# A change to a kernel

A Trainium2 kernel in Tile for eight cores. Each change is traced through the code before it is run; then its result is given, and at the end why.

## The inputs

From the reference program:

~~~python
kernel_name = 'mk_prb_d1_jaxref_r8_40f6f4'
~~~

The reference program's inputs, by name, type and shape, before any split over the cores:

~~~text
L0_attn_x: bfloat16 [2, 1024, 256]
L0_attn_Wq: bfloat16 [256, 256]
L0_attn_Wk: bfloat16 [64, 256]
L0_attn_Wv: bfloat16 [64, 256]
L0_attn_Wo: bfloat16 [256, 256]
L0_ffn_router_w: bfloat16 [256, 8]
L0_ffn_shared_gate: bfloat16 [256, 256]
L0_ffn_shared_up: bfloat16 [256, 256]
L0_ffn_shared_down: bfloat16 [256, 256]
L0_ffn_w_gate: bfloat16 [8, 256, 128]
L0_ffn_w_up: bfloat16 [8, 256, 128]
L0_ffn_w_down: bfloat16 [8, 128, 256]
~~~

## The kernel

This version passes the check below.

~~~python
import math
from contextlib import ExitStack
import numpy as np
import concourse.bass as bass
from concourse import mybir
BF = mybir.dt.bfloat16
F32 = mybir.dt.float32
I32 = mybir.dt.int32
ACT = mybir.ActivationFunctionType
ALU = mybir.AluOpType
AX = mybir.AxisListType
SCALE = 1.0 / math.sqrt(8.0)
EPS = 1e-5
SHIFT2 = 3.2 * 3.2 / 8.0
NB = 2
SB = 3
FW = 264
VW = 72
MW = 64 + VW
ALL = [list(range(8))]
def input_shard_spec():
    return {"L0_attn_x": ("core_a", ("core_b", "hbm"), None)}
def rope_table():
    inv = 1.0 / 10000.0 ** (np.arange(0, 8, 2, dtype=np.float32) / 8)
    fr = np.outer(np.arange(1024, dtype=np.float32), inv).astype(np.float32)
    emb = np.concatenate([fr, fr], -1).astype(np.float64)
    sin = np.sin(emb)
    sin[:, 0:4] *= -1.0
    t = np.concatenate([np.cos(emb), sin], -1).astype(np.float32)
    return np.ascontiguousarray(t.reshape(8, 128, 16).transpose(1, 0, 2).reshape(128, 128))
def kernel(tc, ins, outs):
    nc = tc.nc
    out = outs[0]
    x = ins["L0_attn_x"]
    tab = nc.inline_tensor(rope_table(), name="rope_tab")
    quarter = nc.sync.partition_id() % 4
    with (
        tc.sbuf_pool(name="cst", bufs=1) as cp,
        tc.sbuf_pool(name="wrk", bufs=2) as wp,
        ExitStack() as pools,
        ExitStack() as stack,
    ):
        first = ExitStack()
        pp = first.enter_context(tc.psum_pool(name="pp", bufs=7))
        pz = first.enter_context(tc.psum_pool(name="pz", bufs=1))
        stack.enter_context(tc.manual_schedule())
        nc.scalar.preload_act_table_set("exp_and_others")
        wkv = cp.tile([128, 2, 128], BF, name="wkv")
        wq = cp.tile([128, 2, 256], BF, name="wq")
        nc.scalar.dma_start(out=wq[:], in_=ins["L0_attn_Wq"].rearrange("(c p) f -> p c f", p=128))
        nc.scalar.dma_start(out=wkv[:, 0, :], in_=ins["L0_attn_Wk"].rearrange("o (c f) -> (o c) f", c=2))
        xk = cp.tile([128, 2, 256], BF, name="xk")
        nc.sync.dma_start(out=xk[:], in_=x[0].rearrange("(t p) f -> p t f", p=128))
        cs = cp.tile([128, 2, 16], F32, name="cs")
        nc.sync.dma_start(out=cs[:].rearrange("p t f -> p (t f)"), in_=tab[:, bass.ds(quarter * 32, 32)])
        nc.sync.dma_start(out=wkv[:, 1, :], in_=ins["L0_attn_Wv"].rearrange("o (c f) -> (o c) f", c=2))
        wo = cp.tile([128, 2, 256], BF, name="wo")
        rw = cp.tile([128, 2, 8], BF, name="rw")
        wg = cp.tile([128, 8, 2, 128], BF, name="wg")
        wu = cp.tile([128, 8, 2, 128], BF, name="wu")
        wd = cp.tile([128, 8, 256], BF, name="wd")
        sg = cp.tile([128, 2, 256], BF, name="sg")
        su = cp.tile([128, 2, 256], BF, name="su")
        sd = cp.tile([128, 2, 256], BF, name="sd")
        for w, src in (
            (rw, ins["L0_ffn_router_w"].rearrange("(c p) e -> p c e", p=128)),
            (wo, ins["L0_attn_Wo"].rearrange("(c p) f -> p c f", p=128)),
            (sg, ins["L0_ffn_shared_gate"].rearrange("(p c) f -> p c f", c=2)),
            (su, ins["L0_ffn_shared_up"].rearrange("(p c) f -> p c f", c=2)),
            (wg, ins["L0_ffn_w_gate"].rearrange("e (p c) f -> p e c f", c=2)),
            (wu, ins["L0_ffn_w_up"].rearrange("e (p c) f -> p e c f", c=2)),
            (wd, ins["L0_ffn_w_down"].rearrange("e p f -> p e f")),
            (sd, ins["L0_ffn_shared_down"].rearrange("(c p) f -> p c f", p=128)),
        ):
            nc.sync.dma_start(out=w[:], in_=src)
        idb = cp.tile([128, 128], BF, name="idb")
        nc.gpsimd.memset(idb[:], 0.0)
        nc.gpsimd.affine_select(
            out=idb[:], in_=idb[:], compare_op=ALU.not_equal, fill=1.0, base=0, pattern=[[-1, 128]], channel_multiplier=1
        )
        wz = cp.tile([128, 512], BF, name="wz")
        nc.vector.memset(wz[:], 0.0)
        ones = cp.tile([128, 128], BF, name="ones")
        nc.vector.memset(ones[:], 1.0)
        power = cp.tile([128, 2], F32, name="power")
        nc.vector.memset(power[:, 0:1], -0.5)
        nc.vector.memset(power[:, 1:2], 0.5)
        Kp = cp.tile([128, 8, 2, 4, 32], BF, name="Kp")
        Qp = cp.tile([128, 2, 4, 2, 4, 32], BF, name="Qp")
        Va = cp.tile([128, 8 * VW + 32], BF, name="Va")
        Vv = Va[:, 0 : 8 * VW].rearrange("p (k v) -> p k v", v=VW)
        msg = cp.tile([128, 2, MW], BF, name="msg")
        gath = cp.tile([128, 8, 2, MW], BF, name="gath")
        others = {}
        for eng in (nc.vector, nc.gpsimd):
            p = eng.partition_id()
            others[eng] = [(p // 4) * 4 + (p + i) % 4 for i in range(1, 4)]
        nc.vector.memset(Kp[:].rearrange("p a b c d -> p (a b c d)"), 0.0)
        nc.vector.memset(Qp[:, 0].rearrange("p b c d e -> p (b c d e)"), 0.0)
        nc.vector.memset(Kp[:, :, :, :, 8:9].rearrange("p a b c d -> p (a b c) d"), -1.0)
        nc.gpsimd.memset(msg[:].rearrange("p k v -> p (k v)"), 1.0)
        nc.gpsimd.memset(Va[:, 8 * VW :], 0.0)
        fin = [cp.tile([128, 256], BF, name="fin0"), cp.tile([128, FW], BF, name="fin1")]
        nc.gpsimd.memset(fin[1][:, 256:FW], 0.0)
        WT = cp.tile([128, 2, 384], BF, name="WT")
        ws = cp.tile([128, 384], F32, name="ws")
        wj = cp.tile([128, 128], F32, name="wj")
        wsq = cp.tile([128, 1], F32, name="wsq")
        bm = cp.tile([128, 8], F32, name="bm")
        bmw = cp.tile([128, 8], BF, name="bmw")
        kss = cp.tile([128, 8], F32, name="kss")
        stats = cp.tile([128, 2, 6], F32, name="stats")
        mv = cp.tile([128, 2, 2], F32, name="mv")
        rstd = cp.tile([128, 2, 1], F32, name="rstd")
        negm = cp.tile([128, 2, 1], F32, name="negm")
        rst2 = cp.tile([128, 2, 1], F32, name="rst2")
        csr = cp.tile([128, 2, 16], F32, name="csr")
        xT = cp.tile([128, 2, 2, 128], BF, name="xT")
        KT = cp.tile([128, 8, 2, 128], BF, name="KT")
        QT = [[cp.tile([128, 4, 512], BF, name=f"QT{t}{h}") for h in range(2)] for t in range(2)]
        nc.gpsimd.memset(QT[0][0][:].rearrange("p g f -> p (g f)"), 0.0)
        def warm(w, n, cols=512):
            for _ in range(n):
                nc.tensor.matmul(w[:, 0:cols], lhsT=wz[:, 0:128], rhs=wz[:, 0:cols], start=True, stop=True)
        def rope(eng, dsts, src, c, tmp):
            shape = list(src.shape)
            cc = c[:, :, 0:8].unsqueeze(2).broadcast_to(shape)
            lo = c[:, :, 8:12].unsqueeze(2).broadcast_to(shape[:3] + [4])
            hi = c[:, :, 12:16].unsqueeze(2).broadcast_to(shape[:3] + [4])
            eng.tensor_tensor(tmp[0], src, cc, ALU.mult)
            eng.tensor_tensor(tmp[1][:, :, :, 0:4], src[:, :, :, 4:8], lo, ALU.mult)
            eng.tensor_tensor(tmp[1][:, :, :, 4:8], src[:, :, :, 0:4], hi, ALU.mult)
            for d in dsts:
                eng.tensor_tensor(d, tmp[0], tmp[1], ALU.add)
        own = [cp.tile([128, 384], F32, name=f"own{t}") for t in range(2)]
        def own_project(po, t, c0, c1):
            for ic in range(2):
                nc.tensor.matmul(po[:, 0 : c1 - c0], lhsT=xT[:, t, ic, :], rhs=WT[:, ic, c0:c1], start=ic == 0, stop=ic == 1)
        def own_center(po, o, t, c0, c1):
            nc.vector.scalar_tensor_tensor(own[t][:, c0:c1], ws[:, c0:c1], negm[:, t, :], po[:, c0 - o : c1 - o], ALU.mult, ALU.add)
        def k_slots(k0, n):
            return Kp[:, k0 : k0 + n].rearrange("p k h g s -> p k (h g) s")[:, :, :, 0:8]
        def k_rope(eng, t):
            tk = wp.tile([128, 2, 1, 8, 8], F32, name="tk")
            m = msg[:, t : t + 1, 0:64].rearrange("p k (j d) -> p k j d", d=8)
            s = own[t][:, 128:192].rearrange("p (k j d) -> p k j d", k=1, d=8)
            rope(eng, [k_slots(t, 1), m], s, csr[:, t : t + 1, :], [tk[:, 0], tk[:, 1]])
        def v_scale(t):
            v = msg[:, t, 64:MW].rearrange("p (j s) -> p j s", s=9)[:, :, 0:8]
            nc.vector.tensor_scalar(v, own[t][:, 192:256].rearrange("p (j d) -> p j d", d=8), rstd[:, t, :], None, ALU.mult)
        def k_transpose(pt, k0, n):
            for k in range(n):
                for h in range(2):
                    nc.tensor.transpose(pt[:, k, h, :], Kp[:, k0 + k, h].rearrange("p g s -> p (g s)"), idb[:])
        def k_trans(k0, n=2):
            pt = pm.tile([128, n, 2, 128], BF, name="ptk", tag="m")
            k_transpose(pt, k0, n)
            nc.vector.tensor_copy(KT[:, k0 : k0 + n].rearrange("p k h t -> p (k h t)"), pt[:].rearrange("p k h t -> p (k h t)"))
        def q_src(t, h):
            return own[t][:, h * 256 : h * 256 + 128]
        def q_dst(t, h):
            return Qp[:, t, :, h].rearrange("p r g s -> p g r s")
        def q_shift(t, h):
            sq = wp.tile([128, 16, 8], F32, name="sq")
            s3 = q_src(t, h).rearrange("p (h d) -> p h d", d=8)
            nc.vector.tensor_tensor(sq[:], s3, s3, ALU.mult)
            q2 = wp.tile([128, 16], F32, name="q2")
            nc.vector.tensor_reduce(q2[:], sq[:], AX.X, ALU.add)
            pr = wp.tile([128, 4, 4], F32, name="pr")
            nc.vector.tensor_tensor(
                pr[:], q2[:].rearrange("p (j r) -> p j r", r=4), kss[:, h * 4 : h * 4 + 4].unsqueeze(2).broadcast_to([128, 4, 4]), ALU.mult
            )
            nc.vector.tensor_scalar(pr[:], pr[:], rst2[:, t, :], None, ALU.mult)
            nc.gpsimd.tensor_tensor(q_dst(t, h)[:, :, :, 8], pr[:], power[:, 1:2].unsqueeze(1).broadcast_to([128, 4, 4]), ALU.pow)
        def q_rope(t, h):
            tq = wp.tile([128, 2, 4, 4, 8], F32, name="tq")
            c = csr[:, t : t + 1, :].broadcast_to([128, 4, 16])
            rope(nc.vector, [q_dst(t, h)[:, :, :, 0:8]], q_src(t, h).rearrange("p (j r d) -> p j r d", r=4, d=8), c, [tq[:, 0], tq[:, 1]])
        def q_trans(t, h):
            pt = pm.tile([128, 4, 128], BF, name="ptq", tag="m")
            for r in range(4):
                nc.tensor.transpose(pt[:, r, :], Qp[:, t, r, h].rearrange("p g s -> p (g s)"), idb[:])
            q = wp.tile([128, 4, 128], BF, name="qall")
            nc.vector.tensor_copy(q[:], pt[:])
            for g in range(4):
                gs = slice(32 * g, 32 * g + 32)
                nc.sync.dma_start(out=QT[t][h][gs, g, :], in_=q[gs].rearrange("p r q -> p (r q)"))
        Q0, K, V, Q1 = (0, 128), (128, 192), (192, 256), (256, 384)
        zt = pz.tile([128, 512], F32, name="zt")
        def bank(name, dtype=F32):
            return pp.tile([128, 512 if dtype == F32 else 1024], dtype, name=name, tag="b")
        def wq_copy(eng, oc, pt, o):
            eng(WT[:, :, oc * 256 : oc * 256 + 128], pt[:, o : o + 256].rearrange("p (c o) -> p c o", c=2))
        def wkv_copy(eng, n, pt, o):
            eng(WT[:, :, 128 + n * 64 : 192 + n * 64], pt[:, o : o + 128].rearrange("p (o c) -> p c o", c=2))
        def wq_transpose(oc, pt, o):
            for ic in range(2):
                nc.tensor.transpose(pt[:, o + ic * 128 : o + ic * 128 + 128], wq[:, oc, ic * 128 : ic * 128 + 128], idb[:])
        def w_sums(pt, c0, c1):
            for ic in range(2):
                nc.tensor.matmul(pt[:, 0 : c1 - c0], lhsT=ones[:], rhs=WT[:, ic, c0:c1], start=ic == 0, stop=ic == 1)
        pwk, pwq = bank("pwk", BF), bank("pwq", BF)
        px = [bank("px0", BF), bank("px1", BF)]
        pws = bank("pws")
        po = [bank("po0"), bank("po1")]
        warm(zt, 5)
        for ic in range(2):
            nc.tensor.transpose(px[0][:, ic * 128 : ic * 128 + 128], xk[:, 0, ic * 128 : ic * 128 + 128], idb[:])
        nc.vector.tensor_reduce(bm[:], idb[:].rearrange("p (g d) -> p g d", d=16), AX.X, ALU.add)
        nc.vector.bn_stats(stats[:, 0, :], xk[:, 0])
        nc.vector.bn_aggr(mv[:, 0, :], stats[:, 0, :])
        nc.scalar.copy(xT[:, 0].rearrange("p a b -> p (a b)"), px[0][:, 0:256])
        warm(zt, 1, 256)
        wq_transpose(0, pwq, 0)
        wq_copy(nc.vector.tensor_copy, 0, pwq, 0)
        warm(zt, 1, 256)
        nc.tensor.transpose(pwk[:, 0:128], wkv[:, 0, :], idb[:])
        wkv_copy(nc.scalar.copy, 0, pwk, 0)
        nc.scalar.activation(wj[:], wkv[:, 0, :], ACT.Square, accum_out=wsq[:])
        for ic in range(2):
            nc.tensor.transpose(px[1][:, ic * 128 : ic * 128 + 128], xk[:, 1, ic * 128 : ic * 128 + 128], idb[:])
        w_sums(pws, 0, 192)
        own_project(po[0], 0, 0, 192)
        nc.vector.bn_stats(stats[:, 1, :], xk[:, 1])
        nc.vector.bn_aggr(mv[:, 1, :], stats[:, 1, :])
        nc.vector.tensor_scalar(negm[:], mv[:, :, 0:1], -1.0, None, ALU.mult)
        nc.gpsimd.tensor_scalar(rstd[:], mv[:, :, 1:2], EPS, None, ALU.add)
        nc.gpsimd.tensor_tensor(rstd[:], rstd[:], power[:, 0:1].unsqueeze(1).broadcast_to([128, 2, 1]), ALU.pow)
        nc.scalar.copy(xT[:, 1].rearrange("p a b -> p (a b)"), px[1][:, 0:256])
        nc.vector.tensor_scalar(bmw[:], bm[:], wsq[:], None, ALU.mult)
        pwv = bank("pwv", BF)
        pws2 = bank("pws2")
        nc.tensor.transpose(pwv[:, 256:384], wkv[:, 1, :], idb[:])
        wq_transpose(1, pwv, 0)
        nc.tensor.matmul(pws2[:, 192:200], lhsT=ones[:], rhs=bmw[:], start=True, stop=True)
        nc.vector.tensor_copy(ws[:, 0:192], pws[:, 0:192])
        own_center(po[0], 0, 0, *Q0)
        own_center(po[0], 0, 0, *K)
        nc.vector.tensor_tensor(csr[:], cs[:], rstd[:].broadcast_to([128, 2, 16]), ALU.mult)
        k_rope(nc.gpsimd, 0)
        nc.vector.scalar_tensor_tensor(rst2[:], rstd[:], SHIFT2, rstd[:], ALU.mult, ALU.mult)
        nc.vector.tensor_copy(kss[:], pws2[:, 192:200])
        q_shift(0, 0)
        own_project(po[1], 1, 0, 192)
        own_center(po[1], 0, 1, *K)
        k_rope(nc.gpsimd, 1)
        wkv_copy(nc.scalar.copy, 1, pwv, 256)
        wq_copy(nc.scalar.copy, 1, pwv, 0)
        q_rope(0, 0)
        w_sums(pws2, 192, 384)
        pob = [bank("po0b"), bank("po1b")]
        for t in range(2):
            own_project(pob[t], t, 192, 384)
        warm(zt, 6, 256)
        pk0, pq = bank("pk0", BF), [bank("pqa", BF), bank("pqb", BF)]
        for h in range(2):
            nc.tensor.transpose(pk0[:, h * 128 : h * 128 + 128], Kp[:, 0, h].rearrange("p g s -> p (g s)"), idb[:])
        nc.scalar.copy(KT[:, 0].rearrange("p h t -> p (h t)"), pk0[:, 0:256])
        for b in range(2):
            for r in range(4):
                nc.tensor.transpose(pq[b][:, r * 128 : r * 128 + 128], Qp[:, 0, r, 0].rearrange("p g s -> p (g s)"), idb[:])
        nc.vector.tensor_copy(ws[:, 192:384], pws2[:, 0:192])
        for g in range(4):
            gs = slice(32 * g, 32 * g + 32)
            (nc.vector.tensor_copy if g % 2 == 0 else nc.scalar.copy)(QT[0][0][gs, g, :], pq[g % 2][gs, 0:512])
        for t in range(2):
            own_center(pob[t], 192, t, *V)
            v_scale(t)
        own_center(pob[0], 192, 0, *Q1)
        own_center(pob[1], 192, 1, *Q1)
        own_center(po[1], 0, 1, *Q0)
        first.close()
        psc = pools.enter_context(tc.psum_pool(name="psc", bufs=SB, reuse_waits="tile"))
        pacc = pools.enter_context(tc.psum_pool(name="pacc", bufs=1, reuse_waits="tile"))
        pm = pools.enter_context(tc.psum_pool(name="pm", bufs=1, reuse_waits="tile"))
        with tc.collective(replica_groups=ALL, shared_outs=[gath[:]], sems=1) as cc:
            (recv,) = cc.sems
            inc = cc.remote_dma_broadcast_einops(
                gath[:].rearrange("p r k f -> p r (k f)"), msg[:].rearrange("p k f -> p (k f)"), remote_sem=recv, repeat="R p f -> S p R f"
            )
            cc.wait_inc(recv, inc, acquire=[gath[:]])
        nc.gpsimd.tensor_copy(Vv[:, 0:2], msg[:, :, 64:MW])
        def clear():
            nc.gpsimd.memset(QT[0][1][:].rearrange("p g f -> p (g f)"), 0.0)
            nc.gpsimd.memset(Qp[:, 1].rearrange("p b c d e -> p (b c d e)"), 0.0)
            for h in range(2):
                nc.gpsimd.memset(QT[1][h][:].rearrange("p g f -> p (g f)"), 0.0)
        def unpack_k():
            for i, s in enumerate(others[nc.vector]):
                k0 = 2 + 2 * i
                src = gath[:, bass.ds(s, 1), :, 0:64].rearrange("p o k (j d) -> p (o k) j d", d=8)
                nc.vector.tensor_copy(k_slots(k0, 2), src)
        def unpack_v():
            for i, s in enumerate(others[nc.gpsimd]):
                k0 = 2 + 2 * i
                nc.gpsimd.tensor_copy(Vv[:, k0 : k0 + 2], gath[:, bass.ds(s, 1), :, 64:MW].rearrange("p o k f -> p (o k) f"))
        wsr = cp.tile([128, 8], F32, name="wsr")
        res = cp.tile([128, 2, 256], F32, name="res")
        xn = cp.tile([128, 2, 256], BF, name="xn")
        xnT = cp.tile([128, 2, 256], BF, name="xnT")
        comb = cp.tile([128, 2, 8], BF, name="comb")
        cb = cp.tile([128, 8, 256], BF, name="cb")
        hT = cp.tile([128, 10, 256], BF, name="hT")
        WoT = cp.tile([128, 2, 256], BF, name="WoT")
        def ffn_prep():
            for t in range(2):
                nc.vector.tensor_scalar(xn[:, t, :], xk[:, t, :], negm[:, t, :], rstd[:, t, :], ALU.add, ALU.mult)
            pt = pm.tile([128, 2, 2, 128], BF, name="ptx", tag="m")
            for ic in range(2):
                for t in range(2):
                    nc.tensor.transpose(pt[:, ic, t, :], xn[:, t].rearrange("p (f c) -> p c f", c=2)[:, ic, :], idb[:])
            nc.vector.tensor_copy(xnT[:].rearrange("p a b -> p (a b)"), pt[:].rearrange("p a b c -> p (a b c)"))
        def router():
            pr = pm.tile([128, 3, 8], F32, name="prt", tag="m")
            for ic in range(2):
                nc.tensor.matmul(pr[:, 2, :], lhsT=ones[:], rhs=rw[:, ic, :], start=ic == 0, stop=ic == 1)
            for t in range(2):
                for ic in range(2):
                    nc.tensor.matmul(pr[:, t, :], lhsT=xT[:, t, ic, :], rhs=rw[:, ic, :], start=ic == 0, stop=ic == 1)
            nc.vector.tensor_copy(wsr[:], pr[:, 2, :])
            lg = wp.tile([128, 2, 8], F32, name="lg")
            for t in range(2):
                nc.vector.scalar_tensor_tensor(lg[:, t], wsr[:], negm[:, t, :], pr[:, t, :], ALU.mult, ALU.add)
            nc.vector.tensor_tensor(lg[:], lg[:], rstd[:].broadcast_to([128, 2, 8]), ALU.mult)
            m8 = wp.tile([128, 2, 8], F32, name="m8")
            for t in range(2):
                nc.vector.max(m8[:, t], lg[:, t])
            dl = wp.tile([128, 2, 8], F32, name="dl")
            nc.vector.tensor_tensor(dl[:], lg[:], m8[:, :, 0:1].broadcast_to([128, 2, 8]), ALU.subtract)
            pe = wp.tile([128, 2, 8], F32, name="pe")
            nc.scalar.activation(pe[:], dl[:], ACT.Exp)
            mk = wp.tile([128, 2, 8], F32, name="mk")
            for t in range(2):
                nc.vector.tensor_scalar(mk[:, t], lg[:, t], m8[:, t, 1:2], 0.5, ALU.is_ge, ALU.mult)
            return pe, mk
        routed = []
        def router_b():
            pe, mk = routed.pop()
            sm = wp.tile([128, 2], F32, name="sm")
            nc.vector.tensor_reduce(sm[:], pe[:], AX.X, ALU.add)
            rs = wp.tile([128, 2], F32, name="rs")
            nc.vector.reciprocal(rs[:], sm[:])
            for t in range(2):
                nc.vector.scalar_tensor_tensor(comb[:, t, :], pe[:, t], rs[:, t : t + 1], mk[:, t], ALU.mult, ALU.mult)
        def ffn_comb(b0):
            pc = pm.tile([128, 2, 256], F32, name="pc", tag="m")
            for b in range(2):
                for t in range(2):
                    e = b0 + b
                    nc.tensor.matmul(
                        pc[:, b, t * 128 : t * 128 + 128], lhsT=comb[:, t, e : e + 1].broadcast_to([128, 128]), rhs=idb[:], start=True, stop=True
                    )
            nc.vector.tensor_copy(cb[:, b0 : b0 + 2], pc[:])
        def ffn_block(b):
            pg = pm.tile([128, 2, 256], F32, name="pg", tag="m")
            for n, (w, s) in enumerate(((wg, sg), (wu, su))):
                for ic in range(2):
                    l = w[:, b, ic, :] if b < 8 else s[:, ic, (b - 8) * 128 : (b - 8) * 128 + 128]
                    nc.tensor.matmul(pg[:, n, :], lhsT=l, rhs=xnT[:, ic, :], start=ic == 0, stop=ic == 1)
            th = wp.tile([128, 256], F32, name="th")
            nc.scalar.activation(th[:], pg[:, 0, :], ACT.Tanh, scale=0.5)
            a = wp.tile([128, 256], F32, name="ag")
            nc.vector.scalar_tensor_tensor(a[:], th[:], 1.0, pg[:, 0, :], ALU.add, ALU.mult)
            if b >= 8:
                nc.vector.scalar_tensor_tensor(hT[:, b, :], a[:], 0.5, pg[:, 1, :], ALU.mult, ALU.mult)
                return
            h = wp.tile([128, 256], F32, name="hh")
            nc.vector.tensor_tensor(h[:], a[:], pg[:, 1, :], ALU.mult)
            nc.gpsimd.tensor_tensor(hT[:, b, :], h[:], cb[:, b, :], ALU.mult)
        def ffn_down(t):
            py = pm.tile([128, 256], F32, name="py", tag="m")
            for b in range(10):
                w = wd[:, b, :] if b < 8 else sd[:, b - 8, :]
                nc.tensor.matmul(py[:], lhsT=hT[:, b, t * 128 : t * 128 + 128], rhs=w, start=b == 0, stop=b == 9)
            nc.vector.tensor_tensor(res[:, t, :], py[:], xk[:, t, :], ALU.add)
        def wo_prep():
            pt = pm.tile([128, 2, 2, 128], BF, name="ptw", tag="m")
            for fc in range(2):
                for oc in range(2):
                    nc.tensor.transpose(pt[:, fc, oc, :], wo[:, oc, fc * 128 : fc * 128 + 128], idb[:])
            nc.vector.tensor_copy(WoT[:].rearrange("p a b -> p (a b)"), pt[:].rearrange("p a b c -> p (a b c)"))
        units = [(0, 0), (0, 1), (1, 0), (1, 1)]
        aT = cp.tile([128, 2, 2, 128], BF, name="aT")
        good = cp.tile([128, 4, 16], BF, name="good")
        state = {}
        def finish_a(u, acc, last):
            ab = wp.tile([128, 4, 128], BF, name="ab")
            f = acc[:].rearrange("p (r q) -> p r q", r=4)
            nc.vector.tensor_copy(ab[:], f)
            state[u] = ab
        def finish_b(u, check):
            ab = state[u]
            pt = pm.tile([128, 4, 4, 32], BF, name="pta", tag="m")
            for r in range(4):
                nc.tensor.transpose(pt[:, r].rearrange("p g s -> p (g s)"), ab[:, r, :], idb[:])
            sums = wp.tile([128, 4, 4], F32, name="sums")
            nc.vector.tensor_copy(sums[:], pt[:, :, :, 8])
            rd = wp.tile([128, 4, 4], F32, name="rd")
            nc.vector.reciprocal(rd[:], sums[:])
            at = wp.tile([128, 4, 4, 8], BF, name="at")
            nc.vector.tensor_tensor(
                at[:].rearrange("p g r d -> p r g d"), pt[:, :, :, 0:8], rd[:].unsqueeze(3).broadcast_to([128, 4, 4, 8]), ALU.mult
            )
            state[u] = at
            if check:
                low = wp.tile([128, 16], F32, name="low")
                sf = sums[:].rearrange("p a b -> p (a b)")
                nc.gpsimd.tensor_scalar(low[:], sf, 1e-30, None, ALU.is_ge)
                high = wp.tile([128, 16], F32, name="high")
                nc.gpsimd.tensor_scalar(high[:], sf, 1e30, None, ALU.is_le)
                nc.gpsimd.tensor_tensor(good[:, u, :], low[:], high[:], ALU.mult)
        def finish_c(u):
            t, h = units[u]
            p2 = pm.tile([128, 128], BF, name="pta2", tag="m")
            nc.tensor.transpose(p2[:], state.pop(u)[:].rearrange("p g r d -> p (g r d)"), idb[:])
            nc.vector.tensor_copy(aT[:, t, h, :], p2[:])
        def flag():
            pf = pm.tile([128, 64], F32, name="pf", tag="m")
            nc.tensor.matmul(pf[:], lhsT=ones[:], rhs=good[:].rearrange("p a b -> p (a b)"), start=True, stop=True)
            gm = wp.tile([128, 1], F32, name="gm")
            nc.vector.tensor_reduce(gm[:], pf[:], AX.X, ALU.min)
            nc.vector.tensor_scalar(fin[1][:, 256:257], gm[:], 127.5, None, ALU.is_lt)
        def project(t):
            po = pm.tile([128, 256], F32, name="pop", tag="m")
            for h in range(2):
                nc.tensor.matmul(po[:], lhsT=aT[:, t, h, :], rhs=WoT[:, h, :], start=h == 0, stop=h == 1)
            nc.vector.tensor_tensor(fin[t][:, 0:256], po[:], res[:, t, :], ALU.add)
        def send(t, every):
            with tc.collective(replica_groups=ALL, shared_outs=[every[:]], sems=1) as cc:
                (recv,) = cc.sems
                inc = cc.remote_dma_broadcast_einops(every[:], fin[t][:], remote_sem=recv, repeat="R p f -> S p R f")
                cc.wait_inc(recv, inc, acquire=[every[:]])
            o = out[:, :, :].flatten().rearrange("(r t p f) -> t p r f", t=2, p=128, f=256)[t]
            for b in range(2):
                (nc.sync if b == 0 or t == 0 else nc.scalar).dma_start(out=o[:, 4 * b : 4 * b + 4], in_=every[:, 4 * b : 4 * b + 4, 0:256])
        def attention(extra):
            acc = {}
            pbuf = {}
            def chunk(m, i, hooks):
                u, kt = divmod(m, 8)
                t, h = units[u]
                s = psc.tile([128, NB, 512], F32, name="s", tag="sc")
                for n in range(2):
                    g = 2 * i + n
                    nc.tensor.matmul(
                        s[:, n, :],
                        lhsT=KT[:, kt, h, :],
                        rhs=QT[t][h][:, g, :],
                        start=True,
                        stop=True,
                    )
                for f in hooks:
                    f()
                p = wp.tile([128, NB, 512], BF, name="pexp", bufs=6)
                nc.scalar.activation(p[:].rearrange("p a b -> p (a b)"), s[:].rearrange("p a b -> p (a b)"), ACT.Exp, scale=SCALE)
                pbuf[m, i] = p
            def pv(m):
                u, kt = divmod(m, 8)
                t, h = units[u]
                if kt == 0:
                    acc[u] = pacc.tile([128, 512], F32, name="acc", tag="acc")
                for g in range(4):
                    c = kt * VW + (4 * h + g) * 9
                    nc.tensor.matmul(
                        acc[u][32 * g : 32 * g + 32, :],
                        lhsT=Va[:, c : c + 32],
                        rhs=pbuf[m, g // 2][:, g % 2, :],
                        start=kt == 0,
                        stop=kt == 7,
                        tile_position=(0, 32 * g),
                    )
                if kt == 7:
                    finish_a(u, acc.pop(u), u == 3)
            for m in range(32):
                for i, pos in enumerate("ab"):
                    chunk(m, i, extra.get((m, pos + "0"), ()))
                    for f in extra.get((m, pos), ()):
                        f()
                if m:
                    pv(m - 1)
            pv(31)
        every = [cp.tile([128, 8, 256], BF, name="every0"), cp.tile([128, 8, FW], BF, name="every1")]
        extra = {}
        def add(m, pos, *fs):
            extra.setdefault((m, pos), []).extend(fs)
        def each(f, *args):
            return [lambda a=a: f(*a) for a in args]
        k_trans(1, 1)
        add(0, "a", unpack_k, unpack_v, clear)
        add(1, "a", *each(k_trans, (2,)))
        add(1, "b", *each(k_trans, (4,)))
        add(2, "a", *each(k_trans, (6,)))
        add(2, "b", *each(q_shift, (0, 1)))
        add(3, "a", *each(q_rope, (0, 1)))
        add(3, "b", *each(q_shift, (1, 0), (1, 1)))
        add(4, "a", *each(q_trans, (0, 1)))
        add(4, "b", ffn_prep)
        add(5, "a", wo_prep)
        add(5, "b", lambda: routed.append(router()))
        add(6, "a", router_b)
        add(6, "b", *each(q_rope, (1, 0)))
        add(7, "a", *each(ffn_comb, (0,)))
        add(7, "b", *each(ffn_comb, (2,)))
        add(8, "a", *each(ffn_comb, (4,)))
        add(8, "b", *each(ffn_comb, (6,)))
        for i, m in enumerate((6, 9, 11, 13, 15, 17, 19, 21, 23, 25)):
            add(m, "a0", *each(ffn_block, ((i + 8) % 10,)))
        add(10, "a", *each(finish_b, (0, True)))
        add(10, "b", *each(q_rope, (1, 1)))
        add(12, "a", *each(finish_c, (0,)))
        add(12, "b", *each(q_trans, (1, 0)))
        add(14, "a", *each(q_trans, (1, 1)))
        add(18, "a", *each(finish_b, (1, True)))
        add(20, "a", *each(finish_c, (1,)))
        add(26, "a", *each(finish_b, (2, True)))
        add(26, "b", *each(ffn_down, (0,)))
        add(27, "a", *each(finish_c, (2,)))
        add(27, "b", *each(ffn_down, (1,)))
        add(28, "b", *each(project, (0,)), *each(send, (0, every[0])))
        attention(extra)
        finish_b(3, True)
        finish_c(3)
        project(1)
        flag()
        send(1, every[1])
        stack.close()
        bad = cp.tile([1, 1], I32, name="bad")
        nc.vector.tensor_reduce(bad[:], every[1][0:1, :, 256:257], AX.XY, ALU.max)
        redo = nc.values_load(bad[0:1, 0:1], min_val=0, max_val=1)
        with tc.If(redo > 0):
            for t in range(2):
                for h in range(2):
                    for g in range(4):
                        for r in range(4):
                            s = psc.tile([128, NB, 512], F32, name="smax", tag="sc")
                            for n in range(2):
                                nc.tensor.matmul(
                                    s[:, n, :],
                                    lhsT=QT[t][h][32 * g : 32 * g + 8, g, r * 128 : r * 128 + 128],
                                    rhs=KT[32 * g : 32 * g + 8, 4 * n : 4 * n + 4, h, :],
                                    start=True,
                                    stop=True,
                                )
                            nc.vector.tensor_reduce(Qp[:, t, r, h, g, 8:9], s[:, 0:2].rearrange("p a b -> p (a b)"), AX.X, ALU.max)
                for h in range(2):
                    q_trans(t, h)
            redo_extra = {}
            for u in range(3):
                redo_extra[8 * u + 9, "b"] = [lambda u=u: (finish_b(u, False), finish_c(u))]
            attention(redo_extra)
            finish_b(3, False)
            finish_c(3)
            for t in range(2):
                project(t)
                send(t, every[t])
~~~

## The check

Each version is built for the chip and then run in the instruction-level simulator with its race detector on. The run must end, and the outputs must be finite and agree with the reference within bounds. A version can fail by a data race, a semaphore race, a deadlock, NaN or inf, wrong values, a read of memory that it has not written, or a refusal by the build. The simulator fills memory that was never written with NaN and refuses most reads of bytes that still belong to an earlier tile. Tile gives a tile its slot at its first write; tiles of one tag take their slots in the order in which the code first writes them, while other ready work may be reordered; a deadlock over slots is found when the kernel is built. The race detector takes semaphore waits and drains, with what follows from them, as order. Queue order serves between TensorE's matmuls and transposes, except in the row-tile case below; on another engine it does not order a compute instruction's write after an earlier compute instruction's read, whatever the distance. It also counts as data races, when nothing orders them, two engines on one PSUM bank and 32-partition quadrant, reads included; two matmuls from different row tiles of one tiling mode into one bank and quadrant; and two Pool instructions in which different Q7 cores both read or both write the same 16 partitions, the cores being counted from each operand's start partition. A wait on an engine's compute instruction covers its earlier compute instructions. Most reads of SBUF or PSUM bytes last written under another tensor's name are refused, padding included.

## Change 1, to the kernel above

~~~diff
--- before.py
+++ after.py
@@ -44,11 +44,11 @@
         pp = first.enter_context(tc.psum_pool(name="pp", bufs=7))
         pz = first.enter_context(tc.psum_pool(name="pz", bufs=1))
         stack.enter_context(tc.manual_schedule())
-        nc.scalar.preload_act_table_set("exp_and_others")
         wkv = cp.tile([128, 2, 128], BF, name="wkv")
         wq = cp.tile([128, 2, 256], BF, name="wq")
         nc.scalar.dma_start(out=wq[:], in_=ins["L0_attn_Wq"].rearrange("(c p) f -> p c f", p=128))
         nc.scalar.dma_start(out=wkv[:, 0, :], in_=ins["L0_attn_Wk"].rearrange("o (c f) -> (o c) f", c=2))
+        nc.scalar.preload_act_table_set("exp_and_others")
         xk = cp.tile([128, 2, 256], BF, name="xk")
         nc.sync.dma_start(out=xk[:], in_=x[0].rearrange("(t p) f -> p t f", p=128))
         cs = cp.tile([128, 2, 16], F32, name="cs")
@@ -91,10 +91,6 @@
         Vv = Va[:, 0 : 8 * VW].rearrange("p (k v) -> p k v", v=VW)
         msg = cp.tile([128, 2, MW], BF, name="msg")
         gath = cp.tile([128, 8, 2, MW], BF, name="gath")
-        others = {}
-        for eng in (nc.vector, nc.gpsimd):
-            p = eng.partition_id()
-            others[eng] = [(p // 4) * 4 + (p + i) % 4 for i in range(1, 4)]
         nc.vector.memset(Kp[:].rearrange("p a b c d -> p (a b c d)"), 0.0)
         nc.vector.memset(Qp[:, 0].rearrange("p b c d e -> p (b c d e)"), 0.0)
         nc.vector.memset(Kp[:, :, :, :, 8:9].rearrange("p a b c d -> p (a b c) d"), -1.0)
@@ -103,18 +99,17 @@
         fin = [cp.tile([128, 256], BF, name="fin0"), cp.tile([128, FW], BF, name="fin1")]
         nc.gpsimd.memset(fin[1][:, 256:FW], 0.0)
         WT = cp.tile([128, 2, 384], BF, name="WT")
-        ws = cp.tile([128, 384], F32, name="ws")
         wj = cp.tile([128, 128], F32, name="wj")
         wsq = cp.tile([128, 1], F32, name="wsq")
         bm = cp.tile([128, 8], F32, name="bm")
         bmw = cp.tile([128, 8], BF, name="bmw")
-        kss = cp.tile([128, 8], F32, name="kss")
+        kss = cp.tile([128, 2, 8], F32, name="kss")
         stats = cp.tile([128, 2, 6], F32, name="stats")
         mv = cp.tile([128, 2, 2], F32, name="mv")
         rstd = cp.tile([128, 2, 1], F32, name="rstd")
-        negm = cp.tile([128, 2, 1], F32, name="negm")
         rst2 = cp.tile([128, 2, 1], F32, name="rst2")
         csr = cp.tile([128, 2, 16], F32, name="csr")
+        xc = cp.tile([128, 2, 256], BF, name="xc")
         xT = cp.tile([128, 2, 2, 128], BF, name="xT")
         KT = cp.tile([128, 8, 2, 128], BF, name="KT")
         QT = [[cp.tile([128, 4, 512], BF, name=f"QT{t}{h}") for h in range(2)] for t in range(2)]
@@ -122,7 +117,7 @@
         def warm(w, n, cols=512):
             for _ in range(n):
                 nc.tensor.matmul(w[:, 0:cols], lhsT=wz[:, 0:128], rhs=wz[:, 0:cols], start=True, stop=True)
-        def rope(eng, dsts, src, c, tmp):
+        def rope(eng, dsts, src, c, tmp, between=()):
             shape = list(src.shape)
             cc = c[:, :, 0:8].unsqueeze(2).broadcast_to(shape)
             lo = c[:, :, 8:12].unsqueeze(2).broadcast_to(shape[:3] + [4])
@@ -130,24 +125,22 @@
             eng.tensor_tensor(tmp[0], src, cc, ALU.mult)
             eng.tensor_tensor(tmp[1][:, :, :, 0:4], src[:, :, :, 4:8], lo, ALU.mult)
             eng.tensor_tensor(tmp[1][:, :, :, 4:8], src[:, :, :, 0:4], hi, ALU.mult)
-            for d in dsts:
+            for i, d in enumerate(dsts):
+                if i:
+                    for f in between:
+                        f()
                 eng.tensor_tensor(d, tmp[0], tmp[1], ALU.add)
-        own = [cp.tile([128, 384], F32, name=f"own{t}") for t in range(2)]
+        ownk = cp.tile([128, 2, 64], F32, name="ownk")
+        ownq = cp.tile([128, 3, 128], F32, name="ownq")
         def own_project(po, t, c0, c1):
             for ic in range(2):
-                nc.tensor.matmul(po[:, 0 : c1 - c0], lhsT=xT[:, t, ic, :], rhs=WT[:, ic, c0:c1], start=ic == 0, stop=ic == 1)
-        def own_center(po, o, t, c0, c1):
-            nc.vector.scalar_tensor_tensor(own[t][:, c0:c1], ws[:, c0:c1], negm[:, t, :], po[:, c0 - o : c1 - o], ALU.mult, ALU.add)
+                nc.tensor.matmul(po, lhsT=xT[:, t, ic, :], rhs=WT[:, ic, c0:c1], start=ic == 0, stop=ic == 1)
         def k_slots(k0, n):
             return Kp[:, k0 : k0 + n].rearrange("p k h g s -> p k (h g) s")[:, :, :, 0:8]
-        def k_rope(eng, t):
+        def k_rope(t, between=()):
             tk = wp.tile([128, 2, 1, 8, 8], F32, name="tk")
             m = msg[:, t : t + 1, 0:64].rearrange("p k (j d) -> p k j d", d=8)
-            s = own[t][:, 128:192].rearrange("p (k j d) -> p k j d", k=1, d=8)
-            rope(eng, [k_slots(t, 1), m], s, csr[:, t : t + 1, :], [tk[:, 0], tk[:, 1]])
-        def v_scale(t):
-            v = msg[:, t, 64:MW].rearrange("p (j s) -> p j s", s=9)[:, :, 0:8]
-            nc.vector.tensor_scalar(v, own[t][:, 192:256].rearrange("p (j d) -> p j d", d=8), rstd[:, t, :], None, ALU.mult)
+            rope(nc.gpsimd, [k_slots(t, 1), m], ownk[:, t : t + 1, :].rearrange("p k (j d) -> p k j d", d=8), csr[:, t : t + 1, :], [tk[:, 0], tk[:, 1]], between)
         def k_transpose(pt, k0, n):
             for k in range(n):
                 for h in range(2):
@@ -156,22 +149,37 @@
             pt = pm.tile([128, n, 2, 128], BF, name="ptk", tag="m")
             k_transpose(pt, k0, n)
             nc.vector.tensor_copy(KT[:, k0 : k0 + n].rearrange("p k h t -> p (k h t)"), pt[:].rearrange("p k h t -> p (k h t)"))
+        poq = {}
         def q_src(t, h):
-            return own[t][:, h * 256 : h * 256 + 128]
+            return poq[t, h] if (t, h) in poq else ownq[:, 2 * t + h - 1, :]
+        def q_project():
+            pt = pm.tile([128, 3, 128], F32, name="pq3", tag="m")
+            for n in range(3):
+                t, h = divmod(n + 1, 2)
+                own_project(pt[:, n, :], t, 256 * h, 256 * h + 128)
+            nc.vector.tensor_copy(ownq[:], pt[:])
+        def wq1_prep():
+            pt = pm.tile([128, 256], BF, name="pw1", tag="m")
+            wq_transpose(1, pt, 0)
+            wq_copy(nc.vector.tensor_copy, 1, pt, 0)
         def q_dst(t, h):
             return Qp[:, t, :, h].rearrange("p r g s -> p g r s")
-        def q_shift(t, h):
-            sq = wp.tile([128, 16, 8], F32, name="sq")
-            s3 = q_src(t, h).rearrange("p (h d) -> p h d", d=8)
-            nc.vector.tensor_tensor(sq[:], s3, s3, ALU.mult)
+        def q_norm(t, h, sq=None):
+            if sq is None:
+                sq = wp.tile([128, 16, 8], F32, name="sq")
+                s3 = q_src(t, h).rearrange("p (h d) -> p h d", d=8)
+                nc.vector.tensor_tensor(sq[:], s3, s3, ALU.mult)
             q2 = wp.tile([128, 16], F32, name="q2")
             nc.vector.tensor_reduce(q2[:], sq[:], AX.X, ALU.add)
             pr = wp.tile([128, 4, 4], F32, name="pr")
             nc.vector.tensor_tensor(
-                pr[:], q2[:].rearrange("p (j r) -> p j r", r=4), kss[:, h * 4 : h * 4 + 4].unsqueeze(2).broadcast_to([128, 4, 4]), ALU.mult
+                pr[:], q2[:].rearrange("p (j r) -> p j r", r=4), kss[:, t, h * 4 : h * 4 + 4].unsqueeze(2).broadcast_to([128, 4, 4]), ALU.mult
             )
-            nc.vector.tensor_scalar(pr[:], pr[:], rst2[:, t, :], None, ALU.mult)
+            return pr
+        def q_root(t, h, pr):
             nc.gpsimd.tensor_tensor(q_dst(t, h)[:, :, :, 8], pr[:], power[:, 1:2].unsqueeze(1).broadcast_to([128, 4, 4]), ALU.pow)
+        def q_shift(t, h):
+            q_root(t, h, q_norm(t, h))
         def q_rope(t, h):
             tq = wp.tile([128, 2, 4, 4, 8], F32, name="tq")
             c = csr[:, t : t + 1, :].broadcast_to([128, 4, 16])
@@ -185,73 +193,72 @@
             for g in range(4):
                 gs = slice(32 * g, 32 * g + 32)
                 nc.sync.dma_start(out=QT[t][h][gs, g, :], in_=q[gs].rearrange("p r q -> p (r q)"))
-        Q0, K, V, Q1 = (0, 128), (128, 192), (192, 256), (256, 384)
         zt = pz.tile([128, 512], F32, name="zt")
         def bank(name, dtype=F32):
             return pp.tile([128, 512 if dtype == F32 else 1024], dtype, name=name, tag="b")
         def wq_copy(eng, oc, pt, o):
             eng(WT[:, :, oc * 256 : oc * 256 + 128], pt[:, o : o + 256].rearrange("p (c o) -> p c o", c=2))
-        def wkv_copy(eng, n, pt, o):
-            eng(WT[:, :, 128 + n * 64 : 192 + n * 64], pt[:, o : o + 128].rearrange("p (o c) -> p c o", c=2))
+        def wkv_copy(eng, n, pt):
+            eng(WT[:, :, 128 + n * 64 : 192 + n * 64], pt[:, 0:128].rearrange("p (o c) -> p c o", c=2))
         def wq_transpose(oc, pt, o):
             for ic in range(2):
                 nc.tensor.transpose(pt[:, o + ic * 128 : o + ic * 128 + 128], wq[:, oc, ic * 128 : ic * 128 + 128], idb[:])
-        def w_sums(pt, c0, c1):
+        def center(t):
+            nc.vector.bn_stats(stats[:, t, :], xk[:, t])
+            nc.vector.bn_aggr(mv[:, t, :], stats[:, t, :])
+            nc.vector.tensor_scalar(xc[:, t, :], xk[:, t, :], mv[:, t, 0:1], None, ALU.subtract)
+        def x_transpose(t, pt):
             for ic in range(2):
-                nc.tensor.matmul(pt[:, 0 : c1 - c0], lhsT=ones[:], rhs=WT[:, ic, c0:c1], start=ic == 0, stop=ic == 1)
+                nc.tensor.transpose(pt[:, ic * 128 : ic * 128 + 128], xc[:, t, ic * 128 : ic * 128 + 128], idb[:])
+            nc.scalar.copy(xT[:, t].rearrange("p a b -> p (a b)"), pt[:, 0:256])
+        def scales(t):
+            nc.gpsimd.tensor_scalar(rstd[:, t], mv[:, t, 1:2], EPS, None, ALU.add)
+            nc.gpsimd.tensor_tensor(rstd[:, t], rstd[:, t], power[:, 0:1], ALU.pow)
+            nc.gpsimd.tensor_tensor(rst2[:, t], rstd[:, t], rstd[:, t], ALU.mult)
+            nc.gpsimd.tensor_scalar(csr[:, t], cs[:, t], rstd[:, t], None, ALU.mult)
         pwk, pwq = bank("pwk", BF), bank("pwq", BF)
         px = [bank("px0", BF), bank("px1", BF)]
-        pws = bank("pws")
-        po = [bank("po0"), bank("po1")]
+        poq0 = bank("poq0")
+        pok = [bank("pok0"), bank("pok1")]
+        poq[0, 0] = poq0[:, 0:128]
+        warm(zt, 4)
+        nc.scalar.activation(wj[:], wkv[:, 0, :], ACT.Square, accum_out=wsq[:])
+        nc.tensor.transpose(pwk[:, 0:128], wkv[:, 0, :], idb[:])
+        wkv_copy(nc.scalar.copy, 0, pwk)
+        wq_transpose(0, pwq, 0)
+        wq_copy(nc.scalar.copy, 0, pwq, 0)
+        nc.vector.tensor_reduce(bm[:], idb[:].rearrange("p (g d) -> p g d", d=16), AX.X, ALU.add)
+        center(0)
+        scales(0)
+        warm(zt, 1)
+        x_transpose(0, px[0])
+        nc.vector.tensor_scalar(bmw[:], bm[:], wsq[:], None, ALU.mult)
+        center(1)
+        scales(1)
+        own_project(pok[0][:, 0:192], 0, 0, 192)
+        own_project(poq[0, 0], 0, 0, 128)
+        nc.scalar.copy(ownk[:, 0], pok[0][:, 128:192])
+        sq0 = wp.tile([128, 16, 8], F32, name="sq")
+        nc.scalar.activation(sq0[:].rearrange("p h d -> p (h d)"), pok[0][:, 0:128], ACT.Square)
+        pws, pwv = bank("pws"), bank("pwv", BF)
+        nc.tensor.matmul(pws[:, 0:8], lhsT=ones[:], rhs=bmw[:], start=True, stop=True)
+        x_transpose(1, px[1])
+        nc.tensor.transpose(pwv[:, 0:128], wkv[:, 1, :], idb[:])
+        wkv_copy(nc.scalar.copy, 1, pwv)
+        own_project(pok[1][:, 0:64], 1, 128, 192)
+        nc.scalar.copy(ownk[:, 1], pok[1][:, 0:64])
+        for t in range(2):
+            nc.vector.tensor_scalar(kss[:, t, :], pws[:, 0:8], rst2[:, t], SHIFT2, ALU.mult, ALU.mult)
+        pr0 = q_norm(0, 0, sq0)
+        k_rope(0, [lambda: q_root(0, 0, pr0)])
+        q_rope(0, 0)
+        pov = bank("pov")
+        for t in range(2):
+            own_project(pov[:, t * 64 : t * 64 + 64], t, 192, 256)
+            v = msg[:, t, 64:MW].rearrange("p (j s) -> p j s", s=9)[:, :, 0:8]
+            nc.scalar.activation(v, pov[:, t * 64 : t * 64 + 64].rearrange("p (j d) -> p j d", d=8), ACT.Copy, scale=rstd[:, t, :])
+        k_rope(1)
         warm(zt, 5)
-        for ic in range(2):
-            nc.tensor.transpose(px[0][:, ic * 128 : ic * 128 + 128], xk[:, 0, ic * 128 : ic * 128 + 128], idb[:])
-        nc.vector.tensor_reduce(bm[:], idb[:].rearrange("p (g d) -> p g d", d=16), AX.X, ALU.add)
-        nc.vector.bn_stats(stats[:, 0, :], xk[:, 0])
-        nc.vector.bn_aggr(mv[:, 0, :], stats[:, 0, :])
-        nc.scalar.copy(xT[:, 0].rearrange("p a b -> p (a b)"), px[0][:, 0:256])
-        warm(zt, 1, 256)
-        wq_transpose(0, pwq, 0)
-        wq_copy(nc.vector.tensor_copy, 0, pwq, 0)
-        warm(zt, 1, 256)
-        nc.tensor.transpose(pwk[:, 0:128], wkv[:, 0, :], idb[:])
-        wkv_copy(nc.scalar.copy, 0, pwk, 0)
-        nc.scalar.activation(wj[:], wkv[:, 0, :], ACT.Square, accum_out=wsq[:])
-        for ic in range(2):
-            nc.tensor.transpose(px[1][:, ic * 128 : ic * 128 + 128], xk[:, 1, ic * 128 : ic * 128 + 128], idb[:])
-        w_sums(pws, 0, 192)
-        own_project(po[0], 0, 0, 192)
-        nc.vector.bn_stats(stats[:, 1, :], xk[:, 1])
-        nc.vector.bn_aggr(mv[:, 1, :], stats[:, 1, :])
-        nc.vector.tensor_scalar(negm[:], mv[:, :, 0:1], -1.0, None, ALU.mult)
-        nc.gpsimd.tensor_scalar(rstd[:], mv[:, :, 1:2], EPS, None, ALU.add)
-        nc.gpsimd.tensor_tensor(rstd[:], rstd[:], power[:, 0:1].unsqueeze(1).broadcast_to([128, 2, 1]), ALU.pow)
-        nc.scalar.copy(xT[:, 1].rearrange("p a b -> p (a b)"), px[1][:, 0:256])
-        nc.vector.tensor_scalar(bmw[:], bm[:], wsq[:], None, ALU.mult)
-        pwv = bank("pwv", BF)
-        pws2 = bank("pws2")
-        nc.tensor.transpose(pwv[:, 256:384], wkv[:, 1, :], idb[:])
-        wq_transpose(1, pwv, 0)
-        nc.tensor.matmul(pws2[:, 192:200], lhsT=ones[:], rhs=bmw[:], start=True, stop=True)
-        nc.vector.tensor_copy(ws[:, 0:192], pws[:, 0:192])
-        own_center(po[0], 0, 0, *Q0)
-        own_center(po[0], 0, 0, *K)
-        nc.vector.tensor_tensor(csr[:], cs[:], rstd[:].broadcast_to([128, 2, 16]), ALU.mult)
-        k_rope(nc.gpsimd, 0)
-        nc.vector.scalar_tensor_tensor(rst2[:], rstd[:], SHIFT2, rstd[:], ALU.mult, ALU.mult)
-        nc.vector.tensor_copy(kss[:], pws2[:, 192:200])
-        q_shift(0, 0)
-        own_project(po[1], 1, 0, 192)
-        own_center(po[1], 0, 1, *K)
-        k_rope(nc.gpsimd, 1)
-        wkv_copy(nc.scalar.copy, 1, pwv, 256)
-        wq_copy(nc.scalar.copy, 1, pwv, 0)
-        q_rope(0, 0)
-        w_sums(pws2, 192, 384)
-        pob = [bank("po0b"), bank("po1b")]
-        for t in range(2):
-            own_project(pob[t], t, 192, 384)
-        warm(zt, 6, 256)
         pk0, pq = bank("pk0", BF), [bank("pqa", BF), bank("pqb", BF)]
         for h in range(2):
             nc.tensor.transpose(pk0[:, h * 128 : h * 128 + 128], Kp[:, 0, h].rearrange("p g s -> p (g s)"), idb[:])
@@ -259,16 +266,10 @@
         for b in range(2):
             for r in range(4):
                 nc.tensor.transpose(pq[b][:, r * 128 : r * 128 + 128], Qp[:, 0, r, 0].rearrange("p g s -> p (g s)"), idb[:])
-        nc.vector.tensor_copy(ws[:, 192:384], pws2[:, 0:192])
         for g in range(4):
             gs = slice(32 * g, 32 * g + 32)
             (nc.vector.tensor_copy if g % 2 == 0 else nc.scalar.copy)(QT[0][0][gs, g, :], pq[g % 2][gs, 0:512])
-        for t in range(2):
-            own_center(pob[t], 192, t, *V)
-            v_scale(t)
-        own_center(pob[0], 192, 0, *Q1)
-        own_center(pob[1], 192, 1, *Q1)
-        own_center(po[1], 0, 1, *Q0)
+        del poq[0, 0]
         first.close()
         psc = pools.enter_context(tc.psum_pool(name="psc", bufs=SB, reuse_waits="tile"))
         pacc = pools.enter_context(tc.psum_pool(name="pacc", bufs=1, reuse_waits="tile"))
@@ -280,6 +281,10 @@
             )
             cc.wait_inc(recv, inc, acquire=[gath[:]])
         nc.gpsimd.tensor_copy(Vv[:, 0:2], msg[:, :, 64:MW])
+        others = {}
+        for eng in (nc.vector, nc.gpsimd):
+            p = eng.partition_id()
+            others[eng] = [(p // 4) * 4 + (p + i) % 4 for i in range(1, 4)]
         def clear():
             nc.gpsimd.memset(QT[0][1][:].rearrange("p g f -> p (g f)"), 0.0)
             nc.gpsimd.memset(Qp[:, 1].rearrange("p b c d e -> p (b c d e)"), 0.0)
@@ -294,7 +299,6 @@
             for i, s in enumerate(others[nc.gpsimd]):
                 k0 = 2 + 2 * i
                 nc.gpsimd.tensor_copy(Vv[:, k0 : k0 + 2], gath[:, bass.ds(s, 1), :, 64:MW].rearrange("p o k f -> p (o k) f"))
-        wsr = cp.tile([128, 8], F32, name="wsr")
         res = cp.tile([128, 2, 256], F32, name="res")
         xn = cp.tile([128, 2, 256], BF, name="xn")
         xnT = cp.tile([128, 2, 256], BF, name="xnT")
@@ -304,24 +308,19 @@
         WoT = cp.tile([128, 2, 256], BF, name="WoT")
         def ffn_prep():
             for t in range(2):
-                nc.vector.tensor_scalar(xn[:, t, :], xk[:, t, :], negm[:, t, :], rstd[:, t, :], ALU.add, ALU.mult)
+                nc.vector.tensor_scalar(xn[:, t, :], xk[:, t, :], mv[:, t, 0:1], rstd[:, t, :], ALU.subtract, ALU.mult)
             pt = pm.tile([128, 2, 2, 128], BF, name="ptx", tag="m")
             for ic in range(2):
                 for t in range(2):
                     nc.tensor.transpose(pt[:, ic, t, :], xn[:, t].rearrange("p (f c) -> p c f", c=2)[:, ic, :], idb[:])
             nc.vector.tensor_copy(xnT[:].rearrange("p a b -> p (a b)"), pt[:].rearrange("p a b c -> p (a b c)"))
         def router():
-            pr = pm.tile([128, 3, 8], F32, name="prt", tag="m")
-            for ic in range(2):
-                nc.tensor.matmul(pr[:, 2, :], lhsT=ones[:], rhs=rw[:, ic, :], start=ic == 0, stop=ic == 1)
+            pr = pm.tile([128, 2, 8], F32, name="prt", tag="m")
             for t in range(2):
                 for ic in range(2):
                     nc.tensor.matmul(pr[:, t, :], lhsT=xT[:, t, ic, :], rhs=rw[:, ic, :], start=ic == 0, stop=ic == 1)
-            nc.vector.tensor_copy(wsr[:], pr[:, 2, :])
             lg = wp.tile([128, 2, 8], F32, name="lg")
-            for t in range(2):
-                nc.vector.scalar_tensor_tensor(lg[:, t], wsr[:], negm[:, t, :], pr[:, t, :], ALU.mult, ALU.add)
-            nc.vector.tensor_tensor(lg[:], lg[:], rstd[:].broadcast_to([128, 2, 8]), ALU.mult)
+            nc.vector.tensor_tensor(lg[:], pr[:], rstd[:].broadcast_to([128, 2, 8]), ALU.mult)
             m8 = wp.tile([128, 2, 8], F32, name="m8")
             for t in range(2):
                 nc.vector.max(m8[:, t], lg[:, t])
@@ -490,7 +489,8 @@
         add(1, "a", *each(k_trans, (2,)))
         add(1, "b", *each(k_trans, (4,)))
         add(2, "a", *each(k_trans, (6,)))
-        add(2, "b", *each(q_shift, (0, 1)))
+        add(1, "a", wq1_prep)
+        add(2, "b", q_project, *each(q_shift, (0, 1)))
         add(3, "a", *each(q_rope, (0, 1)))
         add(3, "b", *each(q_shift, (1, 0), (1, 1)))
         add(4, "a", *each(q_trans, (0, 1)))
~~~

### Trace

1. Hunks in order.
 - `preload_act_table_set` moves behind two ScalarE-queue DMAs.
 - `others` moves behind the first collective.
 - `ws`, `negm`, `own`, `wsr` go. `xc`, `ownk`, `ownq` come. `kss` becomes [128,2,8].
 - `rope` and `k_rope` gain `between`. `own_project` takes an AP.
 - `q_shift` splits into `q_norm` and `q_root`. `q_project` and `wq1_prep` use tag "m" of `pm`.
 - The prologue is rewritten over pool `pp` (7 banks, tag "b"), with `center`, `x_transpose` and `scales`.
 - `ffn_prep` and `router` drop `negm` and `wsr`.
 - The schedule adds `wq1_prep` at (1,"a") and `q_project` at (2,"b").

2. Does any line still use a removed name? `negm` was read in `ffn_prep`, `router` and `own_center`. The first now reads `mv[:, t, 0:1]` with `ALU.subtract`, the second uses `lg = pr * rstd`, and the third is gone. `own[t]` was read in `k_rope`, `v_scale` and `q_src`, all replaced or removed. `wkv_copy` has three parameters plus `eng` counted, and both calls pass `(nc.scalar.copy, n, pt)`. No stale reference remains.

3. The algebra. Formerly own = x·W − mean·sum(W). Now `xc = xk - mv[:, t, 0:1]` is transposed into `xT`, so xT·W is the centred projection directly. Variance still comes from `bn_stats` on `xk`. The router reads the same centred `xT`, so pr·rstd equals the former `lg`. The only difference is one bf16 rounding of x−mean. `xn` was already rounded to bf16, but the router's top two could in principle flip on a near tie. That is a residual numeric risk, small in size.

4. The score shift. Formerly pr = q2·kss·(rstd²·SHIFT2). Now `rst2 = rstd*rstd` and `kss[:, t] = pws * rst2[:, t] * SHIFT2`, followed by q2·kss[:, t, h*4:h*4+4]. The products are identical. The root with `power[:, 1:2]` is unchanged. `sq0` is `Square` of `pok[0][:, 0:128]`, which holds WT columns 0..127, the Q half 0 for t=0. It matches `poq[0,0]`, projected with columns 0..128.

5. PSUM slots of tag "b", by first write: pwk, pwq, px0, pok0, poq0, pws, px1. That fills all seven. Then come pwv, pok1, pov, pk0, pqa, pqb, six more. Could one wait on a reader that comes later?
 - pwv can take pwk's slot, whose only reader is the earlier `wkv_copy`.
 - pok1 can take pwq's, read by the earlier `wq_copy`.
 - pov can take px0's, read by the ScalarE copy.
 - pk0, pqa and pqb need three of pok0, poq0, pws, px1, pwv, pok1, pov. poq0's last reader is `q_rope(0, 0)`, pws's is the `kss` loop, and pok0's is the `sq0` activation. All stand before `pk0`.
 No cycle forms: no reader of an old tile waits for a newer one.

6. Were the bytes of WT written before being read? `own_project(pok[0][:, 0:192], 0, 0, 192)` reads columns 0..191: 0..127 from `wq_copy(...,0)` and 128..191 from `wkv_copy(...,0)`. The V projection reads 192..255, written by `wkv_copy(...,1)`. Columns 256..383 are first written in `wq1_prep` at m=1, and `q_project` reads them at m=2. The textual `add(1, "a", wq1_prep)` comes after the m=2 entry, yet `extend` puts it in key (1,"a"), so it runs in trip 1 after `k_trans(2)`. The order holds.

7. Indices of `q_project`: n=0 gives (0,1), n=1 gives (1,0), n=2 gives (1,1). `q_src` uses 2t+h−1, giving 0, 1, 2. Columns are 256h..256h+128, so Q0 for h=0 and Q1 for h=1. The tile is 3·128·4 = 1536 bytes, one bank. Three groups share it. Each `start=True` clears the bank's bits, but the previous group has already received both matmuls, and clearing touches no data. The sums survive.

8. `pov` has two groups at columns 0..63 and 64..127, with a ScalarE read of the first between them. Can TensorE's second group collide with that read? It is one tile and one bank, and Tile serialises same-bank pairs of two engines within a tensor. The second `start=True` leaves the first group's data intact. `pok[0]` is read only by ScalarE and `poq0` only by VectorE, in different banks. The split into two banks keeps those two engines apart.

9. Operand legality.
 - GpSimd now runs `scales` and `k_rope`: `mv`, `rstd`, `rst2`, `csr`, `cs`, `ownk`, `power` and `pr` are all SBUF. No PSUM operand reaches Pool, since `ownk` is filled by `nc.scalar.copy`. All start at partition 0, so each Q7 core stays on its own 16 partitions.
 - VectorE `rope` reads `poq0` as its single PSUM input, with csr in SBUF. The `kss` line has one PSUM tensor and one SBUF pointer. In `router`, `pr` is PSUM and `rstd` is SBUF.
 - In `q_norm` both tensor inputs are SBUF.
 - ScalarE `ACT.Copy` with `scale=rstd[:, t, :]` takes a [128,1] pointer. The Trainium skill's ScalarE page allows per-partition scale and says copy is in every table set. `Square` was already used under this set.

10. Shapes: `rstd[:, t]` and `rst2[:, t]` are [128,1]. `csr[:, t]` and `cs[:, t]` are [128,16]. `power[:, 0:1]` is [128,1]. `tk[:, 0]` is [128,1,8,8], matching `ownk[:, t:t+1]` split by d=8. In `ffn_prep` both pointer scalars are fp32, the same dtype, as one instruction requires.

11. `between`: for t=0 the Pool order is three products, the add into `k_slots`, `q_root(0, 0, pr0)`, then the add into `msg`. `pr0` comes from `q_norm` before `k_rope(0,...)`. Does `q_norm` need anything from Pool after `k_rope`? It needs `kss`, which needs `rst2` from `scales`, issued earlier. No cross wait.
 `q_root` writes slot 8 of Qp while `q_rope` writes 0..7. The zeroing memset of `Qp[:, 0]` precedes both and is a tracked access.

12. Tile reuse in `wp`: `sq` has two slots. sq0 is written by ScalarE and read by VectorE, and its slot is reused by the third `sq` at m=3. That needs VectorE's own release of `sq0`, the same form as before. `tk` has exactly two uses. In `pm`, `pw1` and `pq3` are read by a VectorE copy right after being written, so the single slot frees before the next tile.

13. `poq` is emptied by `del poq[0, 0]` before `first.close()`. No later call uses (0,0): `q_shift` and `q_rope` later take (0,1), (1,0), (1,1), and the redo branch calls only `q_trans`. `psc` (6), `pacc` (1) and `pm` (1) take the eight banks after all `pp` reads. How `reuse_waits="tile"` treats the old banks is not printed.

14. Moved `others`: its first users are `unpack_k` and `unpack_v` in trip 0, after the new place. Only the time of the register reads changes. The table preload still precedes every activation. SBUF: +1024+512+1536+32 against −1536−3072−32−8, a decrease.

15. Weighing. The riskiest new accesses are the `pov` bank shared in time by TensorE and ScalarE, closed by the one tile name `pov = bank("pov")` under bank-level tracking, and WT columns 256..383, closed by `add(1, "a", wq1_prep)`. What remains is the extra bf16 rounding before the router and the unseen pool handover. The forecast is a pass.

Verdict before the run: it passes the check (chance of passing: 84 in 100).

### Result

The version passed the check.

## Why change 1 passed

A near version was refused by the build:

~~~text
AssertionError: tensor_tensor: in0 and in1 cannot both be in PSUM; an instruction reads at most one non-scalar input from PSUM (copy one to SBUF first)
~~~

From that version to this one:

~~~diff
--- before.py
+++ after.py
@@ -165,8 +165,9 @@
         def q_dst(t, h):
             return Qp[:, t, :, h].rearrange("p r g s -> p g r s")
-        def q_norm(t, h):
-            sq = wp.tile([128, 16, 8], F32, name="sq")
-            s3 = q_src(t, h).rearrange("p (h d) -> p h d", d=8)
-            nc.vector.tensor_tensor(sq[:], s3, s3, ALU.mult)
+        def q_norm(t, h, sq=None):
+            if sq is None:
+                sq = wp.tile([128, 16, 8], F32, name="sq")
+                s3 = q_src(t, h).rearrange("p (h d) -> p h d", d=8)
+                nc.vector.tensor_tensor(sq[:], s3, s3, ALU.mult)
             q2 = wp.tile([128, 16], F32, name="q2")
             nc.vector.tensor_reduce(q2[:], sq[:], AX.X, ALU.add)
@@ -235,7 +236,9 @@
         center(1)
         scales(1)
-        own_project(pok[0][:, 0:64], 0, 128, 192)
+        own_project(pok[0][:, 0:192], 0, 0, 192)
         own_project(poq[0, 0], 0, 0, 128)
-        nc.scalar.copy(ownk[:, 0], pok[0][:, 0:64])
+        nc.scalar.copy(ownk[:, 0], pok[0][:, 128:192])
+        sq0 = wp.tile([128, 16, 8], F32, name="sq")
+        nc.scalar.activation(sq0[:].rearrange("p h d -> p (h d)"), pok[0][:, 0:128], ACT.Square)
         pws, pwv = bank("pws"), bank("pwv", BF)
         nc.tensor.matmul(pws[:, 0:8], lhsT=ones[:], rhs=bmw[:], start=True, stop=True)
@@ -247,5 +250,5 @@
         for t in range(2):
             nc.vector.tensor_scalar(kss[:, t, :], pws[:, 0:8], rst2[:, t], SHIFT2, ALU.mult, ALU.mult)
-        pr0 = q_norm(0, 0)
+        pr0 = q_norm(0, 0, sq0)
         k_rope(0, [lambda: q_root(0, 0, pr0)])
         q_rope(0, 0)
~~~

The easiest break was the norm of the first query unit. `q_src(0, 0)` now returns `poq[0, 0]`, which is `poq0[:, 0:128]`, a PSUM tile; before, it returned SBUF `own[t]`. The near version's `q_norm(0, 0)` reached `nc.vector.tensor_tensor(sq[:], s3, s3, ALU.mult)` with that `s3` as both inputs, and the build refused it: in0 and in1 cannot both be in PSUM. The message does not name the line, but this is the only `tensor_tensor` that the lines that differ bypass; all others are the same in the version that passed.

The rule is in the message. The Trainium skill's PSUM page adds that the chip reads a second PSUM tensor input as zeros and reports no error. That is not run here, because the build stopped.

This version projects columns 0..191 into `pok[0][:, 0:192]` and squares the first 128 on ScalarE, with one PSUM input: `nc.scalar.activation(sq0[:]..., pok[0][:, 0:128], ACT.Square)`. `q_norm(0, 0, sq0)` then skips the product. The values match, as both banks hold `xT` for t=0 times `WT` columns 0..127. The later units (0,1), (1,0) and (1,1) read SBUF `ownq`, so their `s3, s3` product is legal. `q_rope(0, 0)` still reads `poq0`, but each product pairs it with SBUF `csr`. Of these two banks, ScalarE reads only `pok[0]` and VectorE only `poq0`.

The trace in hindsight. The forecast was right. Step 9 decided it: it gave each VectorE instruction at most one PSUM tensor input and found "In `q_norm` both tensor inputs are SBUF". Step 4 showed that `sq0` holds the right columns. Neither said that the `sq0` path is what avoids the double PSUM read, and step 15 named other accesses as the riskiest. The seven first-written banks and six later ones, the 1536 bytes of `pq3` and the SBUF decrease (3104 bytes added, 4648 removed) recount correctly. The pass settles two open doubts for the tested inputs in the simulator: the extra bf16 rounding ahead of the router, and the bank handover after `first.close()`, which step 13 left on an unprinted behaviour of `reuse_waits="tile"`.

To carry over. When a change makes a helper read its source straight from PSUM instead of an SBUF copy, check each VectorE instruction in that helper for two PSUM tensor inputs, a squaring that passes the same source twice included.
